# A change to a kernel

A Trainium2 kernel in raw Bass. Each change is traced through the code before it is run; then its result is given, and at the end why.

## The inputs

From the reference program:

~~~python
kernel_name = 'mk_audio_tower_d1_tok_audfeat2048_r4_199ca7'
~~~

The reference program's inputs, by name, type and shape:

~~~text
x: float32 [64, 750, 1]
L0_tok_W: float32 [512, 128]
L0_tok_b: float32 [512]
L0_attn_rms1_w: float32 [512]
L0_attn_in_proj_w: float32 [2688, 512]
L0_attn_dt_proj_w: float32 [1024, 128]
L0_attn_dt_proj_b: float32 [1024]
L0_attn_A_log: float32 [1024, 16]
L0_attn_D_skip: float32 [1024]
L0_attn_out_proj_w: float32 [512, 1024]
L0_attn_rms2_w: float32 [512]
L0_attn_gate_w: float32 [2048, 512]
L0_attn_up_w: float32 [2048, 512]
L0_attn_down_w: float32 [512, 2048]
L0_ffn_w_gate: float32 [2048, 512]
L0_ffn_w_up: float32 [2048, 512]
L0_ffn_w_down: float32 [512, 2048]
~~~

## The kernel

This version passes the check below.

~~~python
from contextlib import ExitStack
import concourse.bass as bass
from concourse import mybir
F32 = mybir.dt.float32
F32R = mybir.dt.float32r
ALU = mybir.AluOpType
ACT = mybir.ActivationFunctionType
P = 128
BATCH, SERIES = 64, 750
PATCH, HOP = 128, 64
STEPS = (SERIES // HOP) - 1
D = 512
DI = 1024
XB = 256
NS = 16
HID = 2048
EPS = 1e-5
NCH = 2
CB = BATCH // NCH
T = CB * STEPS
KD = D // P
KI = DI // P
HT = HID // P
NQ = 4
QU = NS // NQ
UNITS = KI * QU
BANK = 512
IN_DT, IN_X, IN_B, IN_CZ = 0, 1, 3, 5
IN_TILES = 5 + 2 * KI
IN_GROUPS = [(0, 5), (5, 9), (9, 13), (13, 17), (17, 21)]
S_TOKB, S_DTB, S_DSKIP, S_W1, S_W2 = 0, 4, 12, 20, 24
S_ALOG = 28
S_PICKX = S_ALOG + KI * NS
S_IDENT = S_PICKX + P
S_COLS = S_IDENT + P
NH, NB, ND, NC, NG = 3, 3, 2, 2, 4
HALVED = (1, 3)
WSLOT = 2 * D
DVE_SHARE = 6
NRAW, NW = 4, 3
HH = HT // 2
SPLITS = 4 * (HH + KD)
LOADS = KD + SPLITS
def a_steps(c):
    norm = [("tok", c), ("ln1_mean", c), ("ln1_var", c), ("rms1", c)]
    tiles = [[("dtp", c, m), ("xs", c, m), ("in_c", c, m), ("in_z", c, m)] for m in range(KI)]
    first = [("in_dt", c), ("in_b", c, 0), ("in_x", c, 0), ("in_b", c, 1), ("in_x", c, 1)]
    return norm, first, tiles
def m_steps(c):
    s = [("out", c, o) for o in range(KD)] + [("rms2", c)]
    for mlp in range(2):
        if mlp == 1:
            s += [("ln2_mean", c), ("ln2_var", c)]
        for half in range(2):
            s += [("gu", c, mlp, half, j) for j in range(HH)] + [("down", c, mlp, half, o) for o in range(KD)]
    return s
def schedule():
    norm0, first0, tiles0 = a_steps(0)
    norm1, first1, tiles1 = a_steps(1)
    dtp, xs, in_c, in_z = tiles0[0]
    slots = [(None, norm0 + first0[0:3] + [dtp, xs, in_c, in_z]), (None, first0[3:])]
    bg = [half for t in tiles0[1:] for half in (t[0::2], t[1::2])]
    bg += [norm1[0:2], norm1[2:3], norm1[3:4], first1]
    bg += [half for t in tiles1[:KI - 1] for half in (t[0::2], t[1::2])]
    assert len(bg) == UNITS
    slots += list(enumerate(bg))
    steps = m_steps(0)
    dtp, xs, in_c, in_z = tiles1[KI - 1]
    first = [[in_c, in_z] + steps[0:1], steps[1:2] + [dtp], steps[2:3], steps[3:4] + [xs], steps[4:5]]
    rest, left = steps[5:], UNITS - len(first)
    for u, bg in enumerate(first):
        slots.append((UNITS + u, bg))
    for u in range(left):
        slots.append((UNITS + len(first) + u, rest[len(rest) * u // left:len(rest) * (u + 1) // left]))
    slots.append((None, m_steps(1)))
    return slots
MIXFROM = 36
LATE = ("dtp", "xs", "in_c", "in_z", "out")
def late(slots, lag):
    def lag_of(i, s):
        return lag if i == 1 or (s[0] in LATE and slots[i][0] is not None) else 0
    return [(unit, [s for j in range(max(0, i - lag), i + 1) for s in slots[j][1] if lag_of(j, s) == i - j])
            for i, (unit, _) in enumerate(slots)]
def work_bank_uses():
    uses, counts, turn, banks = {}, [0] * NG, 0, NG - 1
    for unit, steps in schedule():
        if unit == UNITS:
            banks, turn = NG, NG - 1
        for s in steps:
            names = {"tok": [("tok", s[1], k) for k in range(KD)],
                     "gu": [(s, "gate"), (s, "up")]}.get(s[0], [s])
            for n in names:
                b = turn % banks
                uses[n] = (b, counts[b])
                counts[b] += 1
                turn += 1
    return uses
def build(nc, patches, tok_w, small, pick, w_in, w_dt, w_stream, out):
    slots = schedule()
    uses = work_bank_uses()
    silus = {s: i for i, s in enumerate(s for _, steps in slots for s in steps if s[0] in ("in_z", "gu"))}
    readers = [s for _, steps in slots for s in steps if s[0] in ("out", "gu", "down")]
    load_of = {s: i for i, s in enumerate(readers)}
    split_loads = [i for i, s in enumerate(readers) if s[0] != "out"]
    split_of = {readers[i]: k for k, i in enumerate(split_loads)}
    c_dram = nc.dram_tensor("c_rows", (NCH * KI, 2, P, T), F32, kind="Internal").ap()
    b_dram = nc.dram_tensor("b_rows", (NCH, XB, T), F32, kind="Internal").ap()
    with ExitStack() as ctx:
        def sb(name, shape, dtype=F32):
            return ctx.enter_context(nc.sbuf_tensor(name, shape, dtype))
        def sem(name):
            return ctx.enter_context(nc.semaphore(name))
        sm = sb("sm", [P, S_COLS])
        a_neg = sb("a_neg", [P, KI * NS])
        mean_w = sb("mean_w", [P, P])
        pick_c = sb("pick_c", [P, NQ * P], F32R)
        h = sb("h", [P, NCH, KD, T])
        a = sb("a", [P, NCH, KD, T])
        sq = sb("sq", [P, KD, T])
        xv = sq[:, 0:2, :]
        bs = sq[:, 2:4, :]
        rstd_ln = sb("rstd_ln", [P, T])
        rstd = sb("rstd", [P, T])
        dt = sb("dt", [P, KI, T])
        xf = sb("xf", [P, KI, T])
        z = sb("z", [P, KI, T])
        yg = sb("yg", [P, KI, T])
        c_part = sb("c_part", [P, 2, T], F32R)
        c_st = sb("c_st", [P, NC, 2, T], F32R)
        pair = sb("pair", [P, 2, T])
        sp_u, sp_l = pair[:, 0, :], pair[:, 1, :]
        gt = pair
        sp_e = sb("sp_e", [P, T])
        gs = sp_e
        th = sb("th", [P, 2, T])
        dtx = sb("dtx", [P, 2, T])
        bb = sb("bb", [P, NB, NQ * T])
        da = sb("da", [P, ND, NQ * T])
        hs = sb("hs", [P, NH, NQ, T])
        acc = sb("acc", [P, 2, T])
        ysum = sb("ysum", [P, T])
        eps_col = sb("eps_col", [P, 1])
        eps_ap = eps_col[:, :]
        with ExitStack() as prep:
            def sb_prep(name, shape):
                return prep.enter_context(nc.sbuf_tensor(name, shape, F32))
            pat = sb_prep("pat", [P, NCH, T])
            tokw = sb_prep("tokw", [P, D])
            win = sb_prep("win", [P, IN_TILES, D])
            wdt = sb_prep("wdt", [P, DI])
            hn = sb_prep("hn", [P, KD, T])
            dti = sb_prep("dti", [P, T])
            pick_in = sb_prep("pick_in", [P, NQ * P])
        wraw = sb("wraw", [P, NRAW, WSLOT])
        ws = sb("ws", [P, NW, 2, WSLOT], F32R)
        hn2 = sb("hn2", [P, 2, KD, T], F32R)
        gated = sb("gated", [P, 2, HH, T], F32R)
        work = [ctx.enter_context(nc.psum_tensor(f"work{i}", [P, BANK], F32)) for i in range(NG)]
        cps = [ctx.enter_context(nc.psum_tensor(f"c_bcast{i}", [P, 2, BANK], F32)) for i in range(2)]
        pat_loaded, tokw_loaded, small_loaded = sem("pat_loaded"), sem("tokw_loaded"), sem("small_loaded")
        win_loaded = [sem(f"win_loaded{g}") for g in range(len(IN_GROUPS))]
        wdt_loaded = sem("wdt_loaded")
        w_loaded = [sem(f"w_loaded{i}") for i in range(NRAW)]
        w_hi_done, w_lo_pool, w_lo_dve = sem("w_hi_done"), sem("w_lo_pool"), sem("w_lo_dve")
        c_hi_done, c_lo_done, c_stored = sem("c_hi_done"), sem("c_lo_done"), sem("c_stored")
        c_loaded = [sem(f"c_loaded{i}") for i in range(NC)]
        pick_loaded, pick_done = sem("pick_loaded"), sem("pick_done")
        hn2_hi, hn2_lo = sem("hn2_hi"), sem("hn2_lo")
        gated_raw, gated_hi, gated_lo = sem("gated_raw"), sem("gated_hi"), sem("gated_lo")
        bb_loaded = [sem(f"bb_loaded{i}") for i in range(NB)]
        b_stored = sem("b_stored")
        out_stored = sem("out_stored")
        consts_done = sem("consts_done")
        a_neg_exp = sem("a_neg_exp")
        a_neg_done = sem("a_neg_done")
        bank_full = [sem(f"bank_full{i}") for i in range(NG)]
        bank_free = [sem(f"bank_free{i}") for i in range(NG)]
        h_done = sem("h_done")
        centered = sem("centered")
        sq_done = sem("sq_done")
        ln_done = sem("ln_done")
        rstd_done = sem("rstd_done")
        norm_done = sem("norm_done")
        dti_done, xv_done, bs_done = sem("dti_done"), sem("xv_done"), sem("bs_done")
        sp_act = sem("sp_act")
        halved_done, h_summed, sum_done, sum_read = sem("halved_done"), sem("h_summed"), sem("sum_done"), sem("sum_read")
        sp_rest, sp_small = sem("sp_rest"), sem("sp_small")
        dt_ready, x_ready, z_ready = sem("dt_ready"), sem("x_ready"), sem("z_ready")
        th_done, th_used = sem("th_done"), sem("th_used")
        dtx_done, dbx_done, da_done, da_zeroed = sem("dtx_done"), sem("dbx_done"), sem("da_done"), sem("da_zeroed")
        scan_done, h_used, y_done = sem("scan_done"), sem("h_used"), sem("y_done")
        c_full, c_free = sem("c_full"), sem("c_free")
        res_done = sem("res_done")
        h1_done, final_done = sem("h1_done"), sem("final_done")
        dve_chain = sem("dve_chain")
        def bank(name):
            return work[uses[name][0]][:, 0:T]
        def full(eng, name):
            name = (name, "up") if name[0] == "gu" else name
            b, n = uses[name]
            eng.wait_ge(bank_full[b], n + 1)
        def free_of(name):
            return bank_free[uses[name][0]]
        def small_ap(col, i):
            return sm[:, col + i:col + i + 1]
        def norm_index(name, c):
            return [("ln1", 0), ("rms1", 0), ("ln1", 1), ("rms1", 1), ("rms2", 0), ("ln2", 0), ("rms2", 1),
                    ("ln2", 1)].index((name, c))
        def ln_index(name, c):
            return [("ln1", 0), ("ln1", 1), ("ln2", 0), ("ln2", 1)].index((name, c))
        def tile_of(s):
            return HH * (4 * s[1] + 2 * s[2] + s[3]) + s[4]
        def down_step(half, o):
            return ("down", half // 4, half // 2 % 2, half % 2, o)
        def mlp_norm(c, mlp):
            return 2 * c + mlp
        def on_dve(k):
            return k % DVE_SHARE == DVE_SHARE - 1
        def low_part(eng, k):
            n = len([i for i in range(k + 1) if on_dve(i) == on_dve(k)])
            eng.wait_ge(w_lo_dve if on_dve(k) else w_lo_pool, n)
        def splits_at(s):
            if s[0] == "out":
                return range(SPLITS * s[1], SPLITS * s[1] + NW - 1) if s[2] == KD - 1 else []
            if s in split_of and split_of[s] % SPLITS < SPLITS - NW + 1:
                return [split_of[s] + NW - 1]
            return []
        block = ctx.enter_context(nc.Block())
        @block.sync
        def _(sp):
            sp.dma_start(pat[:, :, :], patches).then_inc(pat_loaded, 16)
            sp.dma_start(tokw[:, :], tok_w).then_inc(tokw_loaded, 16)
            sp.dma_start(sm[:, :], small).then_inc(small_loaded, 16)
            sp.dma_start(pick_in[:, :], pick).then_inc(pick_loaded, 16)
            for g, (lo, hi) in enumerate(IN_GROUPS):
                sp.dma_start(win[:, lo:hi, :], w_in[:, lo:hi, :]).then_inc(win_loaded[g], 16)
                if g == 0:
                    sp.dma_start(wdt[:, :], w_dt).then_inc(wdt_loaded, 16)
            def load_b(u):
                c, m, q = u // UNITS, u % UNITS // QU, u % QU
                if u >= NB:
                    sp.wait_ge(dbx_done, u - NB + 1)
                if u % UNITS in (0, UNITS // 2):
                    sp.wait_ge(b_stored, 16 * (2 * c + 2 * m // KI + 1))
                rows = b_dram[c].rearrange("(g n) t -> g (n t)", n=NS)
                for g in range(2):
                    src = rows[2 * m + g:2 * m + g + 1, q * NQ * T:(q + 1) * NQ * T].to_broadcast([64, NQ * T])
                    sp.dma_start(bb[64 * g:64 * g + 64, u % NB, :], src).then_inc(bb_loaded[u % NB], 16)
            def load_c(t):
                sp.wait_ge(c_stored, 16 * (t + 1))
                if t >= NC:
                    sp.wait_ge(c_full, 2 * QU * (t - NC + 1))
                for odd in range(2):
                    for part in range(2):
                        src = c_dram[t, part].rearrange("(k o r) t -> o r k t", o=2, r=32)[odd]
                        lo = 64 * odd + 32 * part
                        sp.dma_start(c_st[lo:lo + 32, t % NC, :, :].bitcast(F32), src).then_inc(c_loaded[t % NC], 16)
            def load_w(i):
                if i >= len(readers):
                    return
                if i == 0:
                    full(sp, ("in_z", 1, 0))
                if i >= NRAW:
                    if readers[i - NRAW][0] == "out":
                        full(sp, readers[i - NRAW])
                    else:
                        low_part(sp, split_of[readers[i - NRAW]])
                sp.dma_start(wraw[:, i % NRAW, :], w_stream[i % LOADS]).then_inc(w_loaded[i % NRAW], 16)
            for unit, steps in late(slots, 1):
                if unit is not None and unit + NB - 1 < NCH * UNITS:
                    load_b(unit + NB - 1)
                for s in steps:
                    if s[0] == "in_b":
                        c, i = s[1:]
                        sp.wait_ge(bs_done, 2 * c + i + 1)
                        sp.dma_start(b_dram[c, i * P:(i + 1) * P, :], bs[:, i, :]).then_inc(b_stored, 16)
                        if c + i == 0:
                            for u in range(NB - 1):
                                load_b(u)
                    if s == ("in_c", 0, 0):
                        load_c(0)
                    if s == ("in_z", 1, 0):
                        for i in range(NRAW):
                            load_w(i)
                    if s in load_of and load_of[s] >= 1:
                        load_w(load_of[s] + NRAW - 1)
                if unit is not None and unit % QU == QU // 2 and unit // QU + 1 < NCH * KI:
                    load_c(unit // QU + 1)
            for c in range(NCH):
                for o in range(KD):
                    sp.wait_ge(final_done, KD * c + o + 1)
                    sp.dma_start(out[o * P:(o + 1) * P, c * T:(c + 1) * T], h[:, c, o, :]).then_inc(out_stored, 16)
            sp.wait_ge(out_stored, 16 * NCH * KD)
        @block.gpsimd
        def _(pool):
            nc.gpsimd.memset(da[:, :, :], 0.0).then_inc(da_zeroed, 1)
            def split_low(k):
                pool.wait_ge(w_hi_done, k + 1)
                nc.gpsimd.tensor_tensor(ws[:, k % NW, 1, :], wraw[:, split_loads[k] % NRAW, :],
                                        ws[:, k % NW, 0, :].bitcast(F32), ALU.subtract).then_inc(w_lo_pool, 1)
            def input_term(u):
                c, m, q = u // UNITS, u % UNITS // QU, u % QU
                t = c * KI + m
                if q == 0:
                    pool.wait_ge(dt_ready, t + 1)
                    pool.wait_ge(x_ready, t + 1)
                    if t >= 2:
                        pool.wait_ge(dbx_done, QU * (t - 1))
                    nc.gpsimd.tensor_tensor(dtx[:, t % 2, :], dt[:, m, :], xf[:, m, :], ALU.mult).then_inc(dtx_done, 1)
                    pool.wait_ge(dtx_done, t + 1)
                pool.wait_ge(bb_loaded[u % NB], 32 * (u // NB + 1))
                if u >= NH:
                    if u - NH < UNITS:
                        pool.wait_ge(h_summed, u - NH + 1)
                    else:
                        pool.wait_ge(h_used, u - NH - UNITS + 1)
                nc.gpsimd.tensor_tensor(hs[:, u % NH, :, :], dtx[:, t % 2, :].unsqueeze(1).to_broadcast([P, NQ, T]),
                                        bb[:, u % NB, :].rearrange("p (n t) -> p n t", t=T),
                                        ALU.mult).then_inc(dbx_done, 1)
            def softplus(c, m):
                i = KI * c + m
                pool.wait_ge(sp_rest, i + 1)
                nc.gpsimd.tensor_tensor(sp_u[:, :], sp_u[:, :], sp_l[:, :], ALU.add).then_inc(sp_small, 1)
                pool.wait_ge(sp_small, i + 1)
                nc.gpsimd.tensor_tensor(dt[:, m, :], dt[:, m, :], sp_u[:, :], ALU.add).then_inc(dt_ready, 1)
            for unit, steps in late(slots, 2):
                if unit is not None:
                    input_term(unit)
                for s in steps:
                    if s[0] == "dtp":
                        softplus(s[1], s[2])
                    for k in splits_at(s):
                        if not on_dve(k):
                            split_low(k)
        @block.scalar
        def _(act):
            tables = [""]
            def log_tables():
                if tables[0] != "log":
                    nc.scalar.preload_act_table_set("natural_log_exp_and_others")
                    tables[0] = "log"
            log_tables()
            act.wait_ge(small_loaded, 16)
            nc.scalar.activation(a_neg[:, :], sm[:, S_ALOG:S_ALOG + KI * NS], ACT.Exp).then_inc(a_neg_exp, 1)
            def decay(u):
                c, m, q = u // UNITS, u % UNITS // QU, u % QU
                if u == 0:
                    act.wait_ge(da_zeroed, 1)
                    act.wait_ge(a_neg_done, 1)
                act.wait_ge(dt_ready, c * KI + m + 1)
                if u >= ND:
                    act.wait_ge(scan_done, u - ND + 1)
                src = dt[:, m, :].rearrange("p (b t) -> p b t", t=STEPS)[:, :, 1:]
                for i in range(NQ):
                    dst = da[:, u % ND, i * T:(i + 1) * T].rearrange("p (b t) -> p b t", t=STEPS)[:, :, 1:]
                    n = m * NS + q * NQ + i
                    last = nc.scalar.activation(dst, src, ACT.Exp, scale=a_neg[:, n:n + 1])
                last.then_inc(da_done, 1)
            def split_high(k):
                i = split_loads[k]
                act.wait_ge(w_loaded[i % NRAW], 16 * (i // NRAW + 1))
                if k >= NW:
                    full(act, readers[split_loads[k - NW]])
                nc.scalar.copy(ws[:, k % NW, 0, :], wraw[:, i % NRAW, :]).then_inc(w_hi_done, 1)
            def hn2_high(c, mlp):
                n, v = mlp_norm(c, mlp), norm_index(("rms2", "ln2")[mlp], c)
                if n >= 1:
                    full(act, ("gu", (n - 1) // 2, (n - 1) % 2, 1, HH - 1))
                for k in range(KD):
                    act.wait_ge(norm_done, KD * v + k + 1)
                    nc.scalar.copy(hn2[:, 0, k, :], sq[:, k, :]).then_inc(hn2_hi, 1)
            def gated_high(n):
                act.wait_ge(gated_raw, n + 1)
                if n % HH == 0 and n >= HH:
                    full(act, down_step(n // HH - 1, KD - 1))
                nc.scalar.copy(gated[:, 0, n % HH, :], gt[:, n % 2, :]).then_inc(gated_hi, 1)
            def squares(x, v, written, count):
                log_tables()
                stored = {2: 2, 4: 4}.get(v, 0)
                if stored:
                    act.wait_ge(b_stored, 16 * stored)
                for k in range(KD):
                    act.wait_ge(written, KD * count + k + 1)
                    nc.scalar.activation(sq[:, k, :], x[:, k, :], ACT.Square).then_inc(sq_done, 1)
            def inverse_root(name, v):
                full(act, name)
                nc.scalar.activation(rstd_ln[:, :], bank(name), ACT.Ln, bias=eps_ap).then_inc(free_of(name), 1)
                act.wait_ge(free_of(name), uses[name][1] + 1)
                if v >= 1:
                    act.wait_ge(norm_done, KD * v)
                nc.scalar.activation(rstd[:, :], rstd_ln[:, :], ACT.Exp, scale=-0.5).then_inc(rstd_done, 1)
            def step(s):
                kind, c = s[0], s[1]
                if kind == "tok":
                    for k in range(KD):
                        full(act, ("tok", c, k))
                        nc.scalar.activation(h[:, c, k, :], bank(("tok", c, k)), ACT.Identity,
                                             bias=small_ap(S_TOKB, k)).then_inc(free_of(("tok", c, k)), 1)
                        act.wait_ge(free_of(("tok", c, k)), uses[("tok", c, k)][1] + 1)
                        act.sem_inc(h_done, 1)
                elif kind == "ln1_var":
                    squares(a[:, c, :, :], norm_index("ln1", c), centered, ln_index("ln1", c))
                    inverse_root(s, norm_index("ln1", c))
                elif kind == "rms1":
                    squares(a[:, c, :, :], norm_index("rms1", c), norm_done, norm_index("ln1", c))
                    inverse_root(s, norm_index("rms1", c))
                elif kind == "rms2":
                    squares(a[:, c, :, :], norm_index("rms2", c), res_done, c)
                    inverse_root(s, norm_index("rms2", c))
                    hn2_high(c, 0)
                elif kind == "ln2_var":
                    squares(a[:, c, :, :], norm_index("ln2", c), centered, ln_index("ln2", c))
                    inverse_root(s, norm_index("ln2", c))
                    hn2_high(c, 1)
                elif kind == "in_c":
                    t = KI * c + s[2]
                    if t >= 1:
                        act.wait_ge(c_stored, 16 * t)
                    full(act, s)
                    nc.scalar.copy(c_part[:, 0, :], bank(s)).then_inc(c_hi_done, 1)
                elif kind in ("in_dt", "in_x", "in_b", "xs"):
                    dst, done = {"in_dt": lambda: (dti[:, :], dti_done), "in_x": lambda: (xv[:, s[2], :], xv_done),
                                 "in_b": lambda: (bs[:, s[2], :], bs_done), "xs": lambda: (xf[:, s[2], :], x_ready)}[kind]()
                    if kind == "xs" and c >= 1:
                        act.wait_ge(y_done, KI * (c - 1) + s[2] + 1)
                    full(act, s)
                    nc.scalar.copy(dst, bank(s)).then_inc(done, 1)
                    act.wait_ge(done, {"in_dt": c + 1, "in_x": 2 * c + s[-1] + 1, "in_b": 2 * c + s[-1] + 1}.get(
                        kind, KI * c + s[-1] + 1))
                    act.sem_inc(free_of(s), 1)
                elif kind == "in_z":
                    silu(s, s)
                elif kind == "dtp":
                    m = s[2]
                    i = KI * c + m
                    if c >= 1:
                        act.wait_ge(y_done, KI * (c - 1) + m + 1)
                    log_tables()
                    if i >= 1:
                        act.wait_ge(dt_ready, i)
                    full(act, s)
                    nc.scalar.activation(dt[:, m, :], bank(s), ACT.Relu, bias=small_ap(S_DTB, m))
                    nc.scalar.activation(sp_u[:, :], bank(s), ACT.Abs, bias=small_ap(S_DTB, m)).then_inc(free_of(s), 1)
                    act.wait_ge(free_of(s), uses[s][1] + 1)
                    nc.scalar.activation(sp_u[:, :], sp_u[:, :], ACT.Exp, scale=-1.0).then_inc(sp_act, 1)
                    act.wait_ge(sp_act, 2 * i + 1)
                    nc.scalar.activation(sp_l[:, :], sp_u[:, :], ACT.Ln, bias=1.0).then_inc(sp_act, 1)
                elif kind == "gu":
                    silu(s, (s, "gate"))
                    n, j = tile_of(s), s[4]
                    if j >= 1:
                        gated_high(n - 1)
                    if j == HH - 1:
                        gated_high(n)
            def silu(s, name):
                i = silus[s]
                full(act, name)
                if i >= 2:
                    act.wait_ge(th_used, i - 1)
                tables[0] = "tanh"
                nc.scalar.activation(th[:, i % 2, :], bank(name), ACT.Tanh, scale=0.5).then_inc(th_done, 1)
            def store_c(t):
                act.wait_ge(c_lo_done, t + 1)
                act.dma_start(c_dram[t].rearrange("i p t -> p i t"), c_part[:, :, :].bitcast(F32)).then_inc(c_stored, 16)
            act_slots = late(slots, 1)
            for i, (unit, steps) in enumerate(act_slots):
                if unit == 0:
                    decay(0)
                if unit is not None and unit + 1 < NCH * UNITS:
                    decay(unit + 1)
                for s in act_slots[i - 1][1] if i else []:
                    if s[0] == "in_c":
                        store_c(KI * s[1] + s[2])
                for s in steps:
                    for k in splits_at(s):
                        split_high(k)
                    step(s)
        @block.vector
        def _(dve):
            chain = [0]
            def link(ins):
                chain[0] += 1
                ins.then_inc(dve_chain, 1)
                dve.wait_ge(dve_chain, chain[0])
            nc.vector.memset(eps_ap, EPS)
            nc.vector.memset(mean_w[:, :], 1.0 / D).then_inc(consts_done, 1)
            dve.wait_ge(pick_loaded, 16)
            nc.vector.tensor_copy(pick_c[:, :], pick_in[:, :]).then_inc(pick_done, 1)
            dve.wait_ge(a_neg_exp, 1)
            nc.vector.tensor_scalar(a_neg[:, :], a_neg[:, :], -1.0, None, ALU.mult).then_inc(a_neg_done, 1)
            def scan(u):
                flat = hs[:, u % NH, :, :].rearrange("p n t -> p (n t)")
                dve.wait_ge(dbx_done, u + 1)
                dve.wait_ge(da_done, u + 1)
                nc.vector.tensor_tensor_scan(flat, da[:, u % ND, :], flat, 0.0, ALU.mult, ALU.add).then_inc(scan_done, 1)
            def times_c(u):
                dve.wait_ge(scan_done, u + 1)
                for half in range(2):
                    pair = hs[:, u % NH, 2 * half:2 * half + 2, :]
                    dve.wait_ge(c_full, 2 * u + half + 1)
                    nc.vector.tensor_tensor(pair, pair, cps[half][:, :, 0:T], ALU.mult).then_inc(c_free, 1)
            def add_states(u):
                c, m, q = u // UNITS, u % UNITS // QU, u % QU
                slot = hs[:, u % NH, :, :]
                dve.wait_ge(c_free, 2 * u + 2)
                if c == 0:
                    if q in HALVED:
                        nc.vector.tensor_tensor(slot[:, 0:2, :], slot[:, 0:2, :], slot[:, 2:4, :],
                                                ALU.add).then_inc(halved_done, 1)
                elif q == 0:
                    nc.vector.tensor_tensor(acc[:, :, :], slot[:, 0:2, :], slot[:, 2:4, :], ALU.add).then_inc(h_used, 1)
                else:
                    link(nc.vector.tensor_tensor(acc[:, :, :], acc[:, :, :], slot[:, 0:2, :], ALU.add))
                    nc.vector.tensor_tensor(acc[:, :, :], acc[:, :, :], slot[:, 2:4, :], ALU.add).then_inc(h_used, 1)
                if c == 1:
                    dve.wait_ge(h_used, u - UNITS + 1)
                    if q == QU - 1:
                        link(nc.vector.tensor_tensor(ysum[:, :], acc[:, 0, :], acc[:, 1, :], ALU.add))
                        if m == KI - 1:
                            gate_y(c, m, ysum[:, :])
            def gate_y(c, m, total):
                t = KI * c + m
                dve.wait_ge(x_ready, t + 1)
                if c == 0:
                    dve.wait_ge(sum_done, t + 1)
                nc.vector.scalar_tensor_tensor(out=ysum[:, :], in0=xf[:, m, :], scalar=small_ap(S_DSKIP, m),
                                               in1=total, op0=ALU.mult, op1=ALU.add).then_inc(sum_read, 1)
                dve.wait_ge(sum_read, t + 1)
                dve.wait_ge(z_ready, t + 1)
                if c >= 1:
                    full(dve, ("out", c - 1, KD - 1))
                nc.vector.scalar_tensor_tensor(out=yg[:, m, :], in0=ysum[:, :], scalar=0.5, in1=z[:, m, :],
                                               op0=ALU.mult, op1=ALU.mult).then_inc(y_done, 1)
            def center(name, src, dst, done):
                full(dve, name)
                for k in range(KD):
                    nc.vector.tensor_tensor(dst[:, k, :], src[:, k, :], bank(name), ALU.subtract).then_inc(centered, 1)
                dve.wait_ge(centered, KD * done)
                dve.sem_inc(free_of(name), 1)
            def silu2(s, name, dst, done):
                i = silus[s]
                dve.wait_ge(th_done, i + 1)
                return nc.vector.scalar_tensor_tensor(out=dst, in0=th[:, i % 2, :], scalar=1.0, in1=bank(name),
                                                      op0=ALU.add, op1=ALU.mult)
            def step(s):
                kind, c = s[0], s[1]
                if kind == "ln1_mean":
                    center(s, h[:, c, :, :], a[:, c, :, :], ln_index("ln1", c) + 1)
                elif kind == "ln2_mean":
                    dve.wait_ge(h1_done, KD * (c + 1))
                    center(s, h[:, c, :, :], a[:, c, :, :], ln_index("ln2", c) + 1)
                elif kind in ("ln1_var", "ln2_var"):
                    name = kind[0:3]
                    dst = a[:, c, :, :] if name == "ln1" else sq[:, :, :]
                    dve.wait_ge(rstd_done, norm_index(name, c) + 1)
                    for k in range(KD):
                        nc.vector.tensor_tensor(dst[:, k, :], a[:, c, k, :], rstd[:, :], ALU.mult).then_inc(norm_done, 1)
                    if name == "ln2":
                        hn2_low(c, 1)
                elif kind in ("rms1", "rms2"):
                    dve.wait_ge(rstd_done, norm_index(kind, c) + 1)
                    if (kind, c) == ("rms1", 1):
                        full(dve, ("in_z", 0, KI - 1))
                    dst, w = (hn, S_W1) if kind == "rms1" else (sq, S_W2)
                    for k in range(KD):
                        nc.vector.scalar_tensor_tensor(out=dst[:, k, :], in0=a[:, c, k, :], scalar=small_ap(w, k),
                                                       in1=rstd[:, :], op0=ALU.mult, op1=ALU.mult).then_inc(norm_done, 1)
                    if kind == "rms2":
                        hn2_low(c, 0)
                elif kind == "in_c":
                    t = KI * c + s[2]
                    dve.wait_ge(c_hi_done, t + 1)
                    nc.vector.tensor_tensor(c_part[:, 1, :], bank(s), c_part[:, 0, :].bitcast(F32),
                                            ALU.subtract).then_inc(c_lo_done, 1)
                    dve.wait_ge(c_lo_done, t + 1)
                    dve.sem_inc(free_of(s), 1)
                elif kind == "in_z":
                    if c >= 1:
                        dve.wait_ge(y_done, KI * (c - 1) + s[2] + 1)
                    silu2(s, s, z[:, s[2], :], None).then_inc(z_ready, 1)
                    dve.wait_ge(z_ready, KI * c + s[2] + 1)
                    dve.sem_inc(free_of(s), 1)
                    dve.sem_inc(th_used, 1)
                elif kind == "dtp":
                    i = KI * c + s[2]
                    dve.wait_ge(sp_act, 2 * i + 2)
                    link(nc.vector.tensor_scalar(sp_e[:, :], sp_u[:, :], 1.0, -1.0, ALU.add, ALU.add))
                    nc.vector.tensor_tensor(sp_u[:, :], sp_u[:, :], sp_e[:, :], ALU.subtract).then_inc(sp_rest, 1)
                elif kind == "out":
                    full(dve, s)
                    nc.vector.tensor_tensor(a[:, c, s[2], :], a[:, c, s[2], :], bank(s), ALU.add).then_inc(res_done, 1)
                    dve.wait_ge(res_done, KD * c + s[2] + 1)
                    dve.sem_inc(free_of(s), 1)
                elif kind == "gu":
                    n, j = tile_of(s), s[4]
                    if n == 0:
                        dve.wait_ge(dt_ready, NCH * KI)
                    link(silu2(s, (s, "gate"), gs[:, :], None))
                    dve.sem_inc(free_of((s, "gate")), 1)
                    dve.sem_inc(th_used, 1)
                    full(dve, s)
                    if n >= 2:
                        dve.wait_ge(gated_lo, n - 1)
                    nc.vector.scalar_tensor_tensor(out=gt[:, n % 2, :], in0=gs[:, :], scalar=0.5, in1=bank((s, "up")),
                                                   op0=ALU.mult, op1=ALU.mult).then_inc(gated_raw, 1)
                    if j >= 1:
                        gated_low(n - 1)
                    dve.wait_ge(gated_raw, n + 1)
                    dve.sem_inc(free_of((s, "up")), 1)
                    if j == HH - 1:
                        gated_low(n)
                elif kind == "down":
                    mlp, half, o = s[2], s[3], s[4]
                    full(dve, s)
                    into = a if mlp == 0 else h
                    ins = nc.vector.tensor_tensor(into[:, c, o, :], into[:, c, o, :], bank(s), ALU.add)
                    if (mlp, half) == (1, 1):
                        ins.then_inc(final_done, 1)
                        dve.wait_ge(final_done, KD * c + o + 1)
                    else:
                        link(ins)
                    dve.sem_inc(free_of(s), 1)
                    if (mlp, half) == (0, 1):
                        nc.vector.tensor_tensor(h[:, c, o, :], h[:, c, o, :], a[:, c, o, :], ALU.add).then_inc(h1_done, 1)
            def split_low(k):
                dve.wait_ge(w_hi_done, k + 1)
                nc.vector.tensor_tensor(ws[:, k % NW, 1, :], wraw[:, split_loads[k] % NRAW, :],
                                        ws[:, k % NW, 0, :].bitcast(F32), ALU.subtract).then_inc(w_lo_dve, 1)
            def gated_low(n):
                dve.wait_ge(gated_hi, n + 1)
                nc.vector.tensor_tensor(gated[:, 1, n % HH, :], gt[:, n % 2, :], gated[:, 0, n % HH, :].bitcast(F32),
                                        ALU.subtract).then_inc(gated_lo, 1)
            def hn2_low(c, mlp):
                n = mlp_norm(c, mlp)
                for k in range(KD):
                    dve.wait_ge(hn2_hi, KD * n + k + 1)
                    nc.vector.tensor_tensor(hn2[:, 1, k, :], sq[:, k, :], hn2[:, 0, k, :].bitcast(F32),
                                            ALU.subtract).then_inc(hn2_lo, 1)
            for unit, steps in late(slots, 1):
                pieces = []
                if unit is not None:
                    pieces = [lambda u=unit: scan(u), lambda u=unit: times_c(u), lambda u=unit: add_states(u)]
                    if unit % QU == 0 and 0 < unit <= UNITS:
                        pieces.append(lambda m=unit // QU - 1: gate_y(0, m, work[NG - 1][:, 0:T]))
                    if unit % QU == 0 and unit > UNITS:
                        pieces.insert(2, lambda m=unit // QU - KI - 1: gate_y(1, m, ysum[:, :]))
                todo = []
                for s in steps:
                    todo.append(lambda s=s: step(s))
                    todo += [lambda k=k: split_low(k) for k in splits_at(s) if on_dve(k)]
                mix = pieces + todo
                if unit is not None and unit >= MIXFROM:
                    mix = sum(([p] + todo[i:i + 1] for i, p in enumerate(pieces)), []) + todo[len(pieces):]
                for f in mix:
                    f()
        @block.tensor
        def _(pe):
            def product(name, pairs):
                b, n = uses[name]
                if n >= 1:
                    pe.wait_ge(bank_free[b], n)
                elif b == NG - 1:
                    pe.wait_ge(sum_read, KI)
                for k, (w, x, *ready) in enumerate(pairs):
                    if ready:
                        pe.wait_ge(*ready)
                    last = nc.tensor.matmul(work[b][:, 0:T], w, x, start=(k == 0), stop=(k == len(pairs) - 1))
                last.then_inc(bank_full[b], 1)
            def c_broadcast(u):
                c, m, q = u // UNITS, u % UNITS // QU, u % QU
                t = KI * c + m
                if u == 0:
                    pe.wait_ge(pick_done, 1)
                pe.wait_ge(c_loaded[t % NC], 64 * (t // NC + 1))
                for half in range(2):
                    if u >= 1:
                        pe.wait_ge(c_free, 2 * (u - 1) + half + 1)
                    for i in range(2):
                        lo = (2 * half + i) * P
                        rows = slice(64 * (q % 2), 64 * (q % 2) + 64)
                        last = nc.tensor.matmul(cps[half][:, i, 0:T], pick_c[rows, lo:lo + P],
                                                c_st[rows, t % NC, q // 2, :], start=True, stop=True)
                    last.then_inc(c_full, 1)
            def state_sum(u):
                m, q = u // QU, u % QU
                if q == 0 and m >= 1:
                    pe.wait_ge(sum_read, m)
                if q in HALVED:
                    pe.wait_ge(halved_done, len(HALVED) * m + HALVED.index(q) + 1)
                else:
                    pe.wait_ge(c_free, 2 * u + 2)
                states = NQ // 2 if q in HALVED else NQ
                for i in range(states):
                    last = nc.tensor.matmul(work[NG - 1][:, 0:T], sm[:, S_IDENT:S_IDENT + P], hs[:, u % NH, i, :],
                                            start=(q == 0 and i == 0), stop=(q == QU - 1 and i == states - 1))
                    if i < states - 1:
                        continue
                    last.then_inc(h_summed, 1)
                if q == QU - 1:
                    pe.wait_ge(h_summed, u + 1)
                    pe.sem_inc(sum_done, 1)
            def split_products(w, x, *ready):
                return [(w[i], x[j], *ready) for i, j in ((0, 0), (0, 1), (1, 0))]
            def split_weights(s, i):
                return [ws[:, split_of[s] % NW, part, i * P:(i + 1) * P] for part in range(2)]
            def step(s):
                kind, c = s[0], s[1]
                if kind == "tok":
                    if c == 0:
                        pe.wait_ge(pat_loaded, 16)
                        pe.wait_ge(tokw_loaded, 16)
                    for k in range(KD):
                        product(("tok", c, k), [(tokw[:, k * P:(k + 1) * P], pat[:, c, :])])
                elif kind in ("ln1_mean", "ln2_mean"):
                    if kind == "ln1_mean":
                        pe.wait_ge(consts_done, 1)
                    written = h_done if kind == "ln1_mean" else h1_done
                    product(s, [(mean_w[:, :], h[:, c, k, :], written, KD * c + k + 1) for k in range(KD)])
                elif kind in ("ln1_var", "ln2_var", "rms1", "rms2"):
                    v = norm_index(kind[0:3] if kind[0] == "l" else kind, c)
                    product(s, [(mean_w[:, :], sq[:, k, :], sq_done, KD * v + k + 1) for k in range(KD)])
                elif kind in ("in_dt", "in_x", "in_b", "in_c", "in_z"):
                    t = {"in_dt": IN_DT, "in_x": IN_X + s[-1], "in_b": IN_B + s[-1], "in_c": IN_CZ + 2 * s[-1],
                         "in_z": IN_CZ + 2 * s[-1] + 1}[kind]
                    v = norm_index("rms1", c)
                    if c == 0:
                        for g, (lo, hi) in enumerate(IN_GROUPS):
                            if lo == t:
                                pe.wait_ge(win_loaded[g], 16)
                    product(s, [(win[:, t, k * P:(k + 1) * P], hn[:, k, :], norm_done, KD * v + k + 1) for k in range(KD)])
                elif kind == "dtp":
                    if c == 0 and s[2] == 0:
                        pe.wait_ge(wdt_loaded, 16)
                    pe.wait_ge(dti_done, c + 1)
                    product(s, [(wdt[:, s[2] * P:(s[2] + 1) * P], dti[:, :])])
                elif kind == "xs":
                    m = s[2]
                    if c == 0 and m == 0:
                        pe.wait_ge(small_loaded, 16)
                    pe.wait_ge(xv_done, 2 * c + m // 4 + 1)
                    rows = slice(32 * (m % 4), 32 * (m % 4) + 32)
                    product(s, [(sm[rows, S_PICKX:S_PICKX + P], xv[rows, m // 4, :])])
                elif kind == "out":
                    i = load_of[s]
                    pe.wait_ge(w_loaded[i % NRAW], 16 * (i // NRAW + 1))
                    product(s, [(wraw[:, i % NRAW, m * P:(m + 1) * P], yg[:, m, :], y_done, KI * c + m + 1)
                                for m in range(KI)])
                elif kind == "gu":
                    n = mlp_norm(c, s[2])
                    low_part(pe, split_of[s])
                    for i, part in enumerate(("gate", "up")):
                        product((s, part), [p for k in range(KD) for p in
                                            split_products(
                                                split_weights(s, KD * i + k), [hn2[:, j, k, :] for j in range(2)],
                                                hn2_lo, KD * n + k + 1)])
                elif kind == "down":
                    done = HH * (4 * c + 2 * s[2] + s[3])
                    low_part(pe, split_of[s])
                    product(s, [p for k in range(HH) for p in
                                split_products(split_weights(s, k), [gated[:, j, k, :] for j in range(2)], gated_lo, done + k + 1)])
            for unit, steps in slots:
                if unit is not None:
                    c_broadcast(unit)
                    if 0 < unit <= UNITS:
                        state_sum(unit - 1)
                for s in steps:
                    step(s)
def kernel(**inputs):
    import numpy as np
    import concourse.bacc as bacc
    from concourse.bass_utils import run_bass_kernel_spmd
    g = {k: np.asarray(v) for k, v in inputs.items()}
    f = np.float32
    def cols(v, n):
        return v.reshape(n, P).T
    x = g["x"][:, :, 0]
    starts = [i * HOP for i in range(STEPS)]
    assert starts[-1] + PATCH <= SERIES < starts[-1] + HOP + PATCH
    pat = np.stack([x[:, s:s + PATCH] for s in starts], 1).reshape(BATCH * STEPS, PATCH).T
    pat = pat.reshape(P, NCH, T)
    wi = g["L0_attn_in_proj_w"]
    z0, x0, b0, c0, d0 = 0, DI, DI + XB, DI + 2 * XB, 2 * DI + 2 * XB
    starts = [d0, x0, x0 + P, b0, b0 + P]
    for m in range(KI):
        starts += [c0 + m * P, z0 + m * P]
    by_state = np.arange(P).reshape(P // NS, NS).T.ravel()
    order = {s: (s + by_state if c0 <= s < c0 + DI else s + np.arange(P)) for s in starts}
    w_in = np.stack([wi[order[s]].T.reshape(KD, P, P).transpose(1, 0, 2).reshape(P, D) for s in starts], 1)
    row, ch = np.arange(P)[:, None] % 32, np.arange(P)[None, :]
    pick_x = (row == 16 * (ch // 64) + ch % 16).astype(f)
    pick_c = np.concatenate([row == (P // NS) * i + ch // 16 for i in range(NQ)], 1).astype(f)
    small = np.concatenate([
        cols(g["L0_tok_b"], KD), cols(g["L0_attn_dt_proj_b"], KI), cols(g["L0_attn_D_skip"], KI),
        cols(g["L0_attn_rms1_w"], KD), cols(g["L0_attn_rms2_w"], KD),
        g["L0_attn_A_log"].reshape(KI, P, NS).transpose(1, 0, 2).reshape(P, KI * NS), pick_x, np.eye(P, dtype=f)], 1)
    def mlp(gate, up, down):
        gt = gate.T.reshape(KD, P, HT, P).transpose(2, 1, 0, 3).reshape(HT, P, D)
        ut = up.T.reshape(KD, P, HT, P).transpose(2, 1, 0, 3).reshape(HT, P, D)
        gu = np.concatenate([gt, ut], 2)
        dn = down.reshape(KD, P, 2, HH, P).transpose(2, 0, 4, 3, 1).reshape(2, KD, P, WSLOT)
        return [gu[:HH], dn[0], gu[HH:], dn[1]]
    wo = g["L0_attn_out_proj_w"].reshape(KD, P, KI, P).transpose(0, 3, 2, 1).reshape(KD, P, WSLOT)
    w_stream = np.concatenate([wo] + mlp(g["L0_attn_gate_w"], g["L0_attn_up_w"], g["L0_attn_down_w"])
                           + mlp(g["L0_ffn_w_gate"], g["L0_ffn_w_up"], g["L0_ffn_w_down"]), 0)
    arrays = {
        "patches": pat, "tok_w": g["L0_tok_W"].T, "small": small, "pick": pick_c, "w_in": w_in, "w_dt": g["L0_attn_dt_proj_w"].T,
        "w_stream": w_stream}
    arrays = {k: np.ascontiguousarray(v) for k, v in arrays.items()}
    nc = bacc.Bacc("TRN2", target_bir_lowering=False, num_devices=1)
    aps = [nc.dram_tensor(k, v.shape, mybir.dt.from_np(v.dtype), kind="ExternalInput").ap() for k, v in arrays.items()]
    out = nc.dram_tensor("out", (D, BATCH * STEPS), F32, kind="ExternalOutput").ap()
    build(nc, *aps, out)
    r = run_bass_kernel_spmd(nc, [arrays], core_ids=[0])
    return np.ascontiguousarray(r.results[0]["out"].T).reshape(BATCH, STEPS, D)
~~~

## The check

Each version is built for the chip and then run in the instruction-level simulator with its race detector on. The run must end, and the outputs must be finite and agree with the reference within bounds. A version can fail by a data race, a semaphore race, a deadlock, NaN or inf, wrong values, a read of memory that it has not written, or a refusal by the build. The simulator fills memory that was never written with NaN and refuses most reads of bytes that still belong to an earlier tile.

## Change 1, to the kernel above

~~~diff
--- before.py
+++ after.py
@@ -37,7 +37,7 @@
 HALVED = (1, 3)
 WSLOT = 2 * D
 DVE_SHARE = 6
-NRAW, NW = 4, 3
+NRAW, NW = 3, 4
 HH = HT // 2
 SPLITS = 4 * (HH + KD)
 LOADS = KD + SPLITS
~~~

### Trace

1. The diff has one hunk. `NRAW` goes 4→3, so `wraw` has 3 slots and `w_loaded` 3 semaphores. `NW` goes 3→4, so `ws` has 4 slots. It also moves the `load_w`, `split_high`, `splits_at` and `split_weights` indices, and the addresses of `ws`, `hn2` and `gated`, which lie over the freed prep buffers.

2. Does it fit? T=320, so one row is 1280 B. The tensors before prep sum as follows: sm 1648, a_neg 512, mean_w 512, pick_c 2048, h and a 20480, sq 5120, rstd pair 2560, dt/xf/z/yg 40960, c_part 2560, c_st 5120, pair 2560, sp_e 1280, th 2560, dtx 2560, bb 15360, da 10240, hs 15360, acc 2560, ysum 1280, eps 4. The total is 135284. The later group is wraw 12288 + ws 32768 + hn2 10240 + gated 20480 = 75776. Together they make 211060 B. The Trainium skill's SBUF page gives 224 KiB less 16 KiB of scratch, about 208 KiB. It fits, with about 1,700 B left.

3. Does the shifted overlay race with prep reads? Assuming the space is reused from the same base, ws covers 12288–45056, over `win` tiles. Its first write needs load 4, which now waits `full` of out(0,1). PE issues that product after in_c/in_z(1,7), and the skill's tensor page has matmuls completing in program order. hn2 covers 45056–55296, over wdt and part of hn. `hn2_high` comes after `full` of rms2, and PE runs dtp(1,7) before rms2. wraw ends at 12288, below tile 7 of win at 18944. No race appears here.

4. Slot reuse: load i waits for reader i-3 (`low_part`, or `full` for out). Split k waits `full(act, readers[split_loads[k - NW]])`, the reader of split k-4. Both follow the constants, so the slots are not overwritten early.

5. Which load does each split need? For a reader with load index r and split index j=r-4, `splits_at` now gives k=j+3, which is load r+3. SP at reader r issues `load_w(load_of[s] + NRAW - 1)`, load r+2. So load r+3 is issued only when SP reaches reader r+1. With the old constants the split needed r+2 while SP issued r+3 at r. Question: does SP reach reader r+1 without anything that sits behind split k?

6. First trips: Act handles out(0,3) in slot 36 (lag 1) and splits 0, 1, 2, needing load 6. SP issues load 6 at gu0, slot 37, after `load_b(39)`, which waits dbx_done ≥ 37, that is `input_term(36)`. Pool runs that at the start of slot 36, and it needs h_used ≥ 2, from DVE slot 33. Pool's own out3 splits come in slot 37. This trip gets through.

7. Middle trip with adjacent slots: Act at slot X waits for SP in slot X+1, whose `load_b` needs `input_term(X)`. Pool issues that before its slot X steps, so it also proceeds.

8. Are there readers whose successor is two slots away? `rest` has 50 entries over 27 slots. Indices 20–23 are down(0,0,1,0..3), 24 is ln2_mean, 25 ln2_var, 26 gu(0,1,0,0). Slot u=12 (unit 49) takes [22:24], u=13 (unit 50) takes [24:25], u=14 (unit 51) takes [25:27]. So down(0,0,1,3) sits in unit 49 and the next reader in unit 51.

9. Numbers there: the down has split index 23 and load index 27. 23 < 45, so k=26, which needs load 30. 26%6=2, so its low part belongs to Pool. SP issues load 30 at gu(0,1,0,0), load index 28, in unit 51.

10. Follow SP: unit 51 starts with `load_b(53)`, which runs `sp.wait_ge(dbx_done, u - NB + 1)` = 51. Only `input_term(50)` brings dbx_done to 51, and Pool issues it at the top of slot 50. Before that, Pool in slot 49 must finish `split_low(26)`, which waits w_hi_done ≥ 27. That comes from Act's `split_high(26)`, which waits on `w_loaded[0]` for load 30. Load 30 stands behind `load_b(53)` on SP.

11. Can anything break the ring? down and gu are not in `LATE`, so no lag shifts them. Each queue issues in order. No other place issues load 30 or runs `input_term(50)`. The ring is SP → Pool → Act → SP, independent of timing.

12. Last group, c=1: splits 48–50 need load 58, issued at the next SP reader in a slot without `load_b`. It would be harmless if reached.

13. Weighing: space, overlay and slot reuse hold. The cycle at units 49–51 is certain on every schedule, so a deadlock is the forecast.

Verdict before the run: it deadlocks (chance of passing: 4 in 100).

### Result

The version deadlocked.

~~~text
DeadlockException: Deadlock detected!
simulate(): machine quiescent with 14 timeline(s) still parked — deadlock:
  Core 0: PL waits for ACT, ACT waits for SP, SP waits for PL.
  Core 0: PL is stuck at I-902 (TensorTensor, kernel.py:299): w_hi_done (Sem112) is 26 and must be >= 27. ACT I-2035 (TensorCopy, kernel.py:364) would add 1, but comes 1 instruction after I-2034, where ACT is stuck; 69 more instructions would add to it.
  Core 0: ACT is stuck at I-2034 (EventSemaphore, just before kernel.py:364): w_loaded0 (Sem109) is 160 and must be >= 176. SP I-374 (DMACopy, kernel.py:268) would add 16, but comes 2 instructions after I-371, where SP is stuck; 24 more instructions would add to it.
  Core 0: SP is stuck at I-371 (DMACopy, kernel.py:248): dbx_done (Sem165) is 50 and must be >= 51. PL I-905 (TensorTensor, kernel.py:317) would add 1, but comes 2 instructions after I-902, where PL is stuck; 13 more instructions would add to it.
  Core 0: DVE is stuck at I-3768 (EventSemaphore, just before kernel.py:495): dbx_done (Sem165) is 50 and must 
~~~

## Trying a fix

Steps 9–11 found this ring: w_hi_done 26 of 27 is `split_high(26)`, w_loaded0 160 of 176 is load 30, dbx_done 50 of 51 holds SP's `load_b(53)`. The repair must issue load r+3 at reader r; shortening the split lead would waste the fourth `ws` slot.

~~~diff
--- before.py
+++ after.py
@@ -283,6 +283,6 @@
                         for i in range(NRAW):
                             load_w(i)
-                    if s in load_of and load_of[s] >= 1:
-                        load_w(load_of[s] + NRAW - 1)
+                    if s in load_of:
+                        load_w(load_of[s] + NRAW)
                 if unit is not None and unit % QU == QU // 2 and unit // QU + 1 < NCH * KI:
                     load_c(unit // QU + 1)
~~~

Load 30 now leaves SP at reader 27 in unit 49, ahead of `load_b(53)`. Reader 0 issues load 3, so no load is skipped. Each load now waits for its own reader's low part, split three readers earlier, or for that `out` product. The new risk is SP waiting on `full` of `out` before later `load_b` calls; those products need only earlier slots, so no new ring appears. Chance of passing: 90 in 100.

The patched version passed the check.

The pass confirms the cure in the simulator; it was not run on a chip. Three ahead at "reader r" matches `NW - 1`. "must issue load r+3" is false: an untested lead of two in `splits_at` needs only load r+2. Nor would that waste the fourth `ws` slot: `k % NW` still uses it, and split k still waits only for the reader of split k-4. "Each load" and "three readers earlier" fail too: loads 0–2 wait for `in_z`, splits 0 and 48 come one reader earlier, and splits 1 and 49 two. The waits on `full` of `out` ahead of later `load_b` calls are not a new risk, since the kernel above has them too; SP now reaches each of these slot-reuse waits one reader sooner.

## Why change 1 failed

The rule, from the code and the message, is that a wait cannot be met by work queued behind a wait in the same ring. Before the change, `NW - 1` asked for two loads ahead, and SP had issued that load one reader earlier. A chip would hang too: the Trainium skill's debugging page names unsatisfiable semaphore waits as a cause of kernel hangs.

The trace in hindsight. The forecast was right. Steps 8 to 10 decided it, by the one unit in SP's lagged order without a reader between two that have one.

Step 3 assumed where the freed space begins and left out `gated` and the end of `win` under `hn2`. The failing run stopped too early to settle the later slot reuse; the patched version keeps both sizes and ran to its end, so the check found no fault in it or in the overlay under its order of loads. That the tensors fit, as step 2 found, is borne out by the build, which does not show the exact sum. Step 12 concerns work that the failing version never reached, and the patch changes the load order there, so it stays untested.

To carry over. When the prefetch depth of either of two chained rings changes, compare how far ahead the consumer asks with how far ahead the loader has issued. Where the load comes only at a later reader, follow the loader's queue up to it, above all across gaps between readers in the schedule, and ask whether any wait ahead of it, even an unrelated one, needs work queued behind the consumer.
